# A change to a kernel

A Trainium2 kernel in Tile for eight cores. Each change is traced through the code before it is run; then its result is given, and at the end why.

## The inputs

From the reference program:

~~~python
kernel_name = 'mk_flamingo_gated_d1_seqx_r4_3d1d4a'
~~~

The reference program's inputs, by name, type and shape, before any split over the cores:

~~~text
x: bfloat16 [8, 512, 256]
ctx_1024: bfloat16 [8, 512, 256]
g_xattn: bfloat16 [1]
g_ffn: bfloat16 [1]
L0_xattn_w_q: bfloat16 [256, 256]
L0_xattn_b_q: bfloat16 [256]
L0_xattn_w_k: bfloat16 [256, 256]
L0_xattn_b_k: bfloat16 [256]
L0_xattn_w_v: bfloat16 [256, 256]
L0_xattn_b_v: bfloat16 [256]
L0_xattn_w_o: bfloat16 [256, 256]
L0_xattn_b_o: bfloat16 [256]
L0_ffn_gate_w: bfloat16 [8, 256]
L0_ffn_expert_w: bfloat16 [8, 256, 256]
~~~

## The kernel

This version passes the check below.

~~~python
import numpy as np
import ml_dtypes
import concourse.bass as bass
import concourse.tile as tile
from concourse import mybir
from concourse.libnrt import (
    PhysicalAddress,
    get_dma_mask_from_physical,
    logical_to_physical_core_id,
)
BF = mybir.dt.bfloat16
F32 = mybir.dt.float32
ALU = mybir.AluOpType
ACT = mybir.ActivationFunctionType
AX = mybir.AxisListType
ET = mybir.EngineType
BIG = -1.0e30
def input_shard_spec():
    return {
        "x": (("core_a", "core_b", "hbm"), None, None),
        "ctx_1024": (("core_a", "core_b", "hbm"), None, None),
    }
def _constants():
    ident = np.eye(128, dtype=np.float32)
    maskl = np.zeros((128, 2, 2, 64), np.float32)
    maskr = np.zeros((128, 2, 64), np.float32)
    for r in range(128):
        for half in range(2):
            k = 32 * half + r % 32
            maskl[r, half, :, k] = 1.0
            maskr[r, half, :k] = BIG
    par = np.zeros((128, 2), np.float32)
    for r in range(128):
        par[r, (r // 16) % 2] = 1.0
    sel = np.zeros((128, 8, 128), np.float32)
    for e in range(8):
        sel[e, e, :] = 1.0
    parts = [ident, maskl.reshape(128, 256), maskr.reshape(128, 128), np.full((128, 64), 1 / 128.0, np.float32), sel.reshape(128, 1024), par]
    return np.concatenate(parts, axis=1).astype(ml_dtypes.bfloat16)
def kernel(tc, ins, outs):
    nc = tc.nc
    out = outs[0]
    groups = [list(range(8))]
    table = nc.inline_tensor(_constants(), name="consts_tab")
    with (
        tc.sbuf_pool(name="const", bufs=1) as cp,
        tc.sbuf_pool(name="work", bufs=2) as wp,
        tc.sbuf_pool(name="pp", bufs=6) as pp,
        tc.psum_pool(name="ps", bufs=4) as ps_s,
        tc.psum_pool(name="po", bufs=1) as ps_o,
        tc.psum_pool(name="pm", bufs=1) as ps_m,
    ):
        nct = 128 + 256 + 128 + 64 + 1024 + 2
        consts = cp.tile([128, nct], BF, name="consts")
        x_sb = cp.tile([128, 4, 256], BF, name="x_sb")
        c_sb = cp.tile([128, 4, 256], BF, name="c_sb")
        nc.sync.dma_start(out=x_sb[:], in_=ins["x"][0].rearrange("(j p) d -> p j d", p=128))
        nc.scalar.dma_start(out=c_sb[:], in_=ins["ctx_1024"][0].rearrange("(j p) d -> p j d", p=128))
        nc.sync.dma_start(out=consts[:], in_=table[:])
        w_sb = {}
        for i, n in enumerate(("w_q", "w_k", "w_v", "w_o")):
            t = cp.tile([128, 2, 256], BF, name="sb_" + n)
            eng = (nc.scalar, nc.sync)[i % 2]
            eng.dma_start(out=t[:], in_=ins["L0_xattn_" + n][:].rearrange("(c p) n -> p c n", p=128))
            w_sb[n] = t
        bqk = cp.tile([128, 2, 2], BF, name="bqk")
        nc.gpsimd.dma_start(out=bqk[:, 0, :], in_=ins["L0_xattn_b_q"][:].rearrange("(c p) -> p c", p=128))
        nc.gpsimd.dma_start(out=bqk[:, 1, :], in_=ins["L0_xattn_b_k"][:].rearrange("(c p) -> p c", p=128))
        bvo = cp.tile([128, 2, 256], BF, name="bvo")
        nc.gpsimd.dma_start(out=bvo[:, 0, :], in_=ins["L0_xattn_b_v"][:].partition_broadcast(128))
        nc.gpsimd.dma_start(out=bvo[:, 1, :], in_=ins["L0_xattn_b_o"][:].partition_broadcast(128))
        gg = cp.tile([128, 2], BF, name="gg")
        nc.gpsimd.dma_start(out=gg[:, 0:1], in_=ins["g_xattn"][:].partition_broadcast(128))
        nc.gpsimd.dma_start(out=gg[:, 1:2], in_=ins["g_ffn"][:].partition_broadcast(128))
        gw = cp.tile([8, 256], BF, name="gw")
        nc.gpsimd.dma_start(out=gw[:], in_=ins["L0_ffn_gate_w"][:])
        we = cp.tile([128, 8, 2, 256], BF, name="we")
        for e in range(0, 8, 2):
            nc.sync.dma_start(out=we[:, e : e + 2], in_=ins["L0_ffn_expert_w"][e : e + 2].rearrange("e (c p) h -> p e c h", p=128))
        o = 0
        ident = consts[:, o : o + 128]; o += 128
        maskl = consts[:, o : o + 256].rearrange("p (a k) -> p a k", a=2); o += 256
        maskr = consts[:, o : o + 128].rearrange("p (a k) -> p a k", a=2); o += 128
        c128 = consts[:, o : o + 64]; o += 64
        sel = consts[:, o : o + 1024].rearrange("p (e m) -> p e m", e=8); o += 1024
        par = consts[:, o : o + 2]
        nc.scalar.preload_act_table_set("natural_log_exp_and_others")
        bqkf = cp.tile([128, 2, 2], F32, name="bqkf")
        nc.vector.tensor_copy(out=bqkf[:], in_=bqk[:])
        parf = cp.tile([128, 2], F32, name="parf")
        nc.vector.tensor_copy(out=parf[:], in_=par)
        epsc = cp.tile([128, 1], F32, name="epsc")
        nc.vector.memset(epsc[:], 1e-5)
        tg = cp.tile([128, 2], F32, name="tg")
        nc.scalar.activation(out=tg[:], in_=gg[:], func=ACT.Exp, scale=2.0)
        nc.vector.tensor_scalar(out=tg[:], in0=tg[:], scalar1=1.0, scalar2=None, op0=ALU.add)
        nc.vector.reciprocal(out=tg[:], in_=tg[:])
        nc.vector.tensor_scalar(out=tg[:], in0=tg[:], scalar1=-2.0, scalar2=1.0, op0=ALU.mult, op1=ALU.add)
        wvp = cp.tile([128, 2, 2, 8, 2, 16], BF, name="wvp")
        bvp = cp.tile([128, 2, 8, 2, 16], BF, name="bvp")
        nc.gpsimd.memset(wvp[:], 0.0)
        nc.gpsimd.memset(bvp[:], 0.0)
        for pr in range(2):
            nc.gpsimd.tensor_copy(
                out=wvp[:, :, pr, :, pr, :],
                in_=w_sb["w_v"][:].rearrange("p c (a b d) -> p c a b d", a=8, b=2)[:, :, :, pr, :],
            )
            nc.gpsimd.tensor_copy(
                out=bvp[:, pr, :, pr, :],
                in_=bvo[:, 0, :].rearrange("p (a b d) -> p a b d", a=8, b=2)[:, :, pr, :],
            )
        xb = cp.tile([128, 4, 256], F32, name="xb")
        tbo = cp.tile([128, 256], F32, name="tbo")
        nc.gpsimd.tensor_scalar(out=tbo[:], in0=bvo[:, 1, :], scalar1=tg[:, 0:1], scalar2=None, op0=ALU.mult)
        for j in range(4):
            nc.gpsimd.tensor_tensor(out=xb[:, j, :], in0=x_sb[:, j, :], in1=tbo[:], op=ALU.add)
        def layer_norm_stats(src, n, tag):
            mv = wp.tile([128, n, 2], F32, name="mv" + tag)
            for j in range(n):
                st = wp.tile([128, 6], F32, name="st" + tag)
                nc.vector.bn_stats(out=st[:], in_=src[j])
                nc.vector.bn_aggr(out=mv[:, j, :], in_=st[:])
            rs = wp.tile([128, n], F32, name="rs" + tag)
            nc.scalar.activation(out=rs[:], in_=mv[:, :, 1], func=ACT.Ln, bias=epsc[:])
            nc.scalar.activation(out=rs[:], in_=rs[:], func=ACT.Exp, scale=-0.5)
            return mv, rs
        def transpose8(src, dst):
            pt = ps_m.tile([128, 2, 512], BF, name="pt")
            for j in range(4):
                for kc in range(2):
                    nc.tensor.transpose(pt[:, kc, 128 * j : 128 * j + 128], src[:, j, 128 * kc : 128 * kc + 128], ident)
            nc.scalar.copy(out=dst[:], in_=pt[:])
        cT = cp.tile([128, 2, 512], BF, name="cT")
        transpose8(c_sb, cT)
        mv, rs = layer_norm_stats([x_sb[:, j, :] for j in range(4)], 4, "a")
        xn = cp.tile([128, 4, 256], BF, name="xn")
        for j in range(4):
            nc.vector.tensor_scalar(out=xn[:, j, :], in0=x_sb[:, j, :], scalar1=mv[:, j, 0:1], scalar2=rs[:, j : j + 1], op0=ALU.subtract, op1=ALU.mult)
        xT = cp.tile([128, 2, 512], BF, name="xT")
        transpose8(xn, xT)
        QT, KT2 = [], []
        for hc in range(2):
            pk = ps_s.tile([128, 512], F32, name="s")
            for kc in range(2):
                nc.tensor.matmul(pk[:], lhsT=w_sb["w_k"][:, kc, 128 * hc : 128 * hc + 128], rhs=cT[:, kc, :], start=kc == 0, stop=kc == 1)
            kt = cp.tile([128, 512], BF, name=f"kt{hc}")
            nc.scalar.activation(out=kt[:], in_=pk[:], func=ACT.Identity, bias=bqkf[:, 1, hc : hc + 1])
            k2 = cp.tile([128, 8, 2, 64], BF, name=f"k2{hc}")
            for pr in range(2):
                nc.vector.tensor_scalar(out=k2[:, :, pr, :], in0=kt[:].rearrange("p (c k) -> p c k", c=8), scalar1=parf[:, pr : pr + 1], scalar2=None, op0=ALU.mult)
            KT2.append(k2)
        for hc in range(2):
            pq = ps_s.tile([128, 512], F32, name="s")
            for kc in range(2):
                nc.tensor.matmul(pq[:], lhsT=w_sb["w_q"][:, kc, 128 * hc : 128 * hc + 128], rhs=xT[:, kc, :], start=kc == 0, stop=kc == 1)
            q = cp.tile([128, 512], BF, name=f"q{hc}")
            nc.vector.tensor_scalar(out=q[:], in0=pq[:], scalar1=bqkf[:, 0, hc : hc + 1], scalar2=None, op0=ALU.add)
            QT.append(q)
        gwT = cp.tile([128, 2, 8], BF, name="gwT")
        pg = ps_m.tile([128, 2, 8], BF, name="pt")
        for kc in range(2):
            nc.tensor.transpose(pg[:, kc, :], gw[:, 128 * kc : 128 * kc + 128], ident[0:8, 0:8])
        nc.vector.tensor_copy(out=gwT[:], in_=pg[:])
        weT = cp.tile([128, 8, 2, 256], BF, name="weT")
        def expert_transpose(e):
            pt = ps_m.tile([128, 2, 256], BF, name="pt")
            for hc in range(2):
                for fc in range(2):
                    nc.tensor.transpose(pt[:, hc, 128 * fc : 128 * fc + 128], we[:, e, fc, 128 * hc : 128 * hc + 128], ident)
            nc.vector.tensor_copy(out=weT[:, e], in_=pt[:])
        res = cp.tile([128, 4, 256], BF, name="res")
        recv = cp.tile([128, 8, 4, 256], BF, name="recv")
        coll = tc.collective(replica_groups=groups, shared_outs=[recv[:]], sems=4)
        cc = coll.__enter__()
        O = [ps_o.tile([128, 512], F32, name=f"o{hc}") for hc in range(2)]
        def attend(c):
            n = 512 - 64 * c
            pv = ps_m.tile([128, 256], F32, name="pv")
            for pr in range(2):
                dst = pv[64 * pr : 64 * pr + 64, :]
                for kc in range(2):
                    nc.tensor.matmul(dst, lhsT=cT[:, kc, 64 * c : 64 * c + 64], rhs=wvp[:, kc, pr], start=kc == 0, stop=False)
                nc.tensor.matmul(dst, lhsT=c128, rhs=bvp[:, pr], start=False, stop=True)
            z = wp.tile([128, 8], F32, name="z")
            P = []
            for hc in range(2):
                for p in range(4):
                    r = slice(32 * p, 32 * p + 32)
                    s = ps_s.tile([128, 512], F32, name="s")
                    nc.tensor.matmul(s[:, 0:n], lhsT=KT2[hc][r, c], rhs=QT[hc][r, 64 * c :], start=True, stop=False)
                    for half in range(2):
                        nc.tensor.matmul(s[:, 0:64], lhsT=maskl[r, half, :], rhs=maskr[r, half, :], start=False, stop=half == 1)
                    pe = pp.tile([128, 512], BF, name="pe", bufs=18)
                    nc.scalar.activation(out=pe[:, 0:n], in_=s[:, 0:n], func=ACT.Exp, scale=0.25, accum_out=z[:, 4 * hc + p : 4 * hc + p + 1])
                    P.append(pe)
            rz = wp.tile([128, 8], F32, name="rz")
            nc.vector.reciprocal(out=rz[:], in_=z[:])
            vp = wp.tile([128, 8, 32], BF, name="vp")
            nc.vector.tensor_tensor(out=vp[:], in0=pv[:].rearrange("p (a d) -> p a d", a=8), in1=rz[:].unsqueeze(2).broadcast_to([128, 8, 32]), op=ALU.mult)
            for hc in range(2):
                for p in range(4):
                    r = slice(32 * p, 32 * p + 32)
                    nc.tensor.matmul(O[hc][r, 64 * c :], lhsT=vp[:, 4 * hc + p, :], rhs=P[4 * hc + p][:, 0:n], start=c == 0, stop=c == 7, skip_group_check=True, tile_position=(0, 32 * p))
        def finish(j):
            tsl = slice(128 * j, 128 * j + 128)
            ot = wp.tile([128, 2, 128], BF, name="ot")
            for hc in range(2):
                nc.vector.tensor_copy(out=ot[:, hc, :], in_=O[hc][:, tsl])
            pa = ps_m.tile([128, 256], F32, name="pv")
            for hc in range(2):
                nc.tensor.matmul(pa[:], lhsT=ot[:, hc, :], rhs=w_sb["w_o"][:, hc, :], start=hc == 0, stop=hc == 1)
            x1 = wp.tile([128, 256], F32, name="x1")
            nc.vector.scalar_tensor_tensor(out=x1[:], in0=pa[:], scalar=tg[:, 0:1], in1=xb[:, j, :], op0=ALU.mult, op1=ALU.add)
            mv, rs = layer_norm_stats([x1[:]], 1, "b")
            y = wp.tile([128, 256], BF, name="y")
            nc.vector.tensor_scalar(out=y[:], in0=x1[:], scalar1=mv[:, 0, 0:1], scalar2=rs[:, 0:1], op0=ALU.subtract, op1=ALU.mult)
            py = ps_m.tile([128, 2, 128], BF, name="pt")
            for kc in range(2):
                nc.tensor.transpose(py[:, kc, :], y[:, 128 * kc : 128 * kc + 128], ident)
            yT = wp.tile([128, 2, 128], BF, name="yT")
            nc.vector.tensor_copy(out=yT[:], in_=py[:])
            psc = ps_m.tile([128, 8], F32, name="pt")
            for kc in range(2):
                nc.tensor.matmul(psc[:], lhsT=yT[:, kc, :], rhs=gwT[:, kc, :], start=kc == 0, stop=kc == 1)
            sc = wp.tile([128, 8], F32, name="sc")
            nc.vector.tensor_copy(out=sc[:], in_=psc[:])
            mx = wp.tile([128, 1], F32, name="mx")
            nc.vector.tensor_reduce(out=mx[:], in_=sc[:], axis=AX.X, op=ALU.max)
            oh = wp.tile([128, 8], BF, name="oh")
            nc.vector.tensor_scalar(out=oh[:], in0=sc[:], scalar1=mx[:, 0:1], scalar2=None, op0=ALU.is_ge)
            pot = ps_m.tile([8, 128], BF, name="pt")
            nc.tensor.transpose(pot[:], oh[:], ident)
            ohT = wp.tile([8, 128], BF, name="ohT")
            nc.vector.tensor_copy(out=ohT[:], in_=pot[:])
            ym = wp.tile([128, 8, 2, 128], BF, name="ym")
            for half in range(2):
                pb = ps_m.tile([128, 4, 128], F32, name="pt")
                for e in range(4):
                    nc.tensor.matmul(pb[:, e, :], lhsT=sel[0:8, 4 * half + e, :], rhs=ohT[:], start=True, stop=True)
                ob = wp.tile([128, 4, 128], BF, name="ob")
                nc.scalar.copy(out=ob[:], in_=pb[:])
                for kc in range(2):
                    nc.vector.tensor_tensor(
                        out=ym[:, 4 * half : 4 * half + 4, kc, :],
                        in0=ob[:],
                        in1=yT[:, kc, :].unsqueeze(1).broadcast_to([128, 4, 128]),
                        op=ALU.mult,
                    )
            pf = ps_m.tile([128, 256], F32, name="pv")
            for e in range(8):
                for kc in range(2):
                    nc.tensor.matmul(pf[:], lhsT=ym[:, e, kc, :], rhs=weT[:, e, kc, :], start=e == 0 and kc == 0, stop=False, skip_group_check=True)
            for kc in range(2):
                nc.tensor.matmul(pf[:, 128 * kc : 128 * kc + 128], lhsT=yT[:, kc, :], rhs=ident, start=False, stop=True, skip_group_check=True)
            nc.vector.scalar_tensor_tensor(out=res[:, j, :], in0=pf[:], scalar=tg[:, 1:2], in1=x1[:], op0=ALU.mult, op1=ALU.add)
        def send(j):
            for arm in tc.SwitchCoreId([ET.Pool], n=128):
                rank = arm.logical % 8
                root = logical_to_physical_core_id(arm.logical - rank, arm.node_id_4, trn_type="TRN2")
                if rank:
                    pa = PhysicalAddress.from_phys(root, node_id=arm.node_id_4)
                    cc.remote_dma(
                        recv[:, rank, j, :],
                        res[:, j, :],
                        remote_sem=cc.sems[j],
                        pid=pa.pnc,
                        routing_id=pa.rid,
                        dma_engine_mask=get_dma_mask_from_physical(int(arm) % 128, root),
                    )
                else:
                    cc.wait_entry_barrier(synchronizes=[recv[:]])
                    inc = 0
                    for r in range(1, 8):
                        src = logical_to_physical_core_id(arm.logical + r, arm.node_id_4, trn_type="TRN2")
                        inc += bin(get_dma_mask_from_physical(src, int(arm) % 128)).count("1")
                    cc.wait_inc(cc.sems[j], inc, acquire=[recv[:]])
                    dst = out[:].rearrange("b (j p) d -> j p b d", p=128)[j]
                    nc.gpsimd.dma_start(out=dst[:, 1:8, :], in_=recv[:, 1:8, j, :])
                    nc.gpsimd.dma_start(out=dst[:, 0, :], in_=res[:, j, :])
        for c in range(8):
            attend(c)
            if c == 1:
                for e in range(8):
                    expert_transpose(e)
            if c % 2 == 1:
                finish(c // 2)
                send(c // 2)
        coll.__exit__(None, None, None)
~~~

## The check

Each version is built for the chip and then run in the instruction-level simulator with its race detector on. The run must end, and the outputs must be finite and agree with the reference within bounds. A version can fail by a data race, a semaphore race, a deadlock, NaN or inf, wrong values, a read of memory that it has not written, or a refusal by the build. The simulator fills memory that was never written with NaN and refuses most reads of bytes that still belong to an earlier tile. Tile gives a tile its slot at its first write; tiles of one tag take their slots in the order in which the code first writes them, while other ready work may be reordered; a deadlock over slots is found when the kernel is built.

## Change 1, to the kernel above

~~~diff
--- before.py
+++ after.py
@@ -21,7 +21,6 @@
         "ctx_1024": (("core_a", "core_b", "hbm"), None, None),
     }
 def _constants():
-    ident = np.eye(128, dtype=np.float32)
     maskl = np.zeros((128, 2, 2, 64), np.float32)
     maskr = np.zeros((128, 2, 64), np.float32)
     for r in range(128):
@@ -30,229 +29,310 @@
             maskl[r, half, :, k] = 1.0
             maskr[r, half, :k] = BIG
     par = np.zeros((128, 2), np.float32)
+    pm = np.zeros((128, 2), np.float32)
     for r in range(128):
         par[r, (r // 16) % 2] = 1.0
-    sel = np.zeros((128, 8, 128), np.float32)
-    for e in range(8):
-        sel[e, e, :] = 1.0
-    parts = [ident, maskl.reshape(128, 256), maskr.reshape(128, 128), np.full((128, 64), 1 / 128.0, np.float32), sel.reshape(128, 1024), par]
+        pm[r, r // 64] = 1.0
+    rev = np.broadcast_to(8.0 - np.arange(8, dtype=np.float32), (128, 8))
+    parts = [maskl.reshape(128, 256), maskr.reshape(128, 128), np.full((128, 128), 1 / 128.0, np.float32), rev, pm, par]
     return np.concatenate(parts, axis=1).astype(ml_dtypes.bfloat16)
 def kernel(tc, ins, outs):
     nc = tc.nc
     out = outs[0]
     groups = [list(range(8))]
-    table = nc.inline_tensor(_constants(), name="consts_tab")
+    consts_np = _constants()
+    nct = consts_np.shape[1]
+    table = nc.inline_tensor(consts_np, name="consts_tab")
+    pe, act, dve, pool, sp = nc.tensor, nc.scalar, nc.vector, nc.gpsimd, nc.sync
     with (
         tc.sbuf_pool(name="const", bufs=1) as cp,
         tc.sbuf_pool(name="work", bufs=2) as wp,
-        tc.sbuf_pool(name="pp", bufs=6) as pp,
+        tc.sbuf_pool(name="pp", bufs=18) as pp,
         tc.psum_pool(name="ps", bufs=4) as ps_s,
         tc.psum_pool(name="po", bufs=1) as ps_o,
         tc.psum_pool(name="pm", bufs=1) as ps_m,
+        tc.manual_schedule(engines={ET.PE, ET.Activation, ET.DVE, ET.Pool, ET.SP}),
     ):
-        nct = 128 + 256 + 128 + 64 + 1024 + 2
+        ident = cp.tile([128, 128], BF, name="ident")
+        pool.memset(ident[:], 1.0)
+        pool.affine_select(out=ident[:], in_=ident[:], pattern=[[-1, 128]], compare_op=ALU.is_equal, fill=0.0, base=0, channel_multiplier=1)
+        epsc = cp.tile([128, 1], F32, name="epsc")
+        dve.memset(epsc[:], 1e-5)
         consts = cp.tile([128, nct], BF, name="consts")
         x_sb = cp.tile([128, 4, 256], BF, name="x_sb")
         c_sb = cp.tile([128, 4, 256], BF, name="c_sb")
-        nc.sync.dma_start(out=x_sb[:], in_=ins["x"][0].rearrange("(j p) d -> p j d", p=128))
-        nc.scalar.dma_start(out=c_sb[:], in_=ins["ctx_1024"][0].rearrange("(j p) d -> p j d", p=128))
-        nc.sync.dma_start(out=consts[:], in_=table[:])
+        sp.dma_start(out=x_sb[:], in_=ins["x"][0].rearrange("(j p) d -> p j d", p=128))
+        act.dma_start(out=c_sb[:], in_=ins["ctx_1024"][0].rearrange("(j p) d -> p j d", p=128))
         w_sb = {}
-        for i, n in enumerate(("w_q", "w_k", "w_v", "w_o")):
+        for n, eng in (("w_q", sp), ("w_k", act), ("w_v", sp)):
             t = cp.tile([128, 2, 256], BF, name="sb_" + n)
-            eng = (nc.scalar, nc.sync)[i % 2]
             eng.dma_start(out=t[:], in_=ins["L0_xattn_" + n][:].rearrange("(c p) n -> p c n", p=128))
             w_sb[n] = t
+        act.preload_act_table_set("natural_log_exp_and_others")
+        sp.dma_start(out=consts[:], in_=table[:])
+        wo = cp.tile([128, 2, 256], BF, name="sb_w_o")
+        sp.dma_start(out=wo[:], in_=ins["L0_xattn_w_o"][:].rearrange("(c p) n -> p c n", p=128))
         bqk = cp.tile([128, 2, 2], BF, name="bqk")
-        nc.gpsimd.dma_start(out=bqk[:, 0, :], in_=ins["L0_xattn_b_q"][:].rearrange("(c p) -> p c", p=128))
-        nc.gpsimd.dma_start(out=bqk[:, 1, :], in_=ins["L0_xattn_b_k"][:].rearrange("(c p) -> p c", p=128))
+        pool.dma_start(out=bqk[:, 1, :], in_=ins["L0_xattn_b_k"][:].rearrange("(c p) -> p c", p=128))
+        pool.dma_start(out=bqk[:, 0, :], in_=ins["L0_xattn_b_q"][:].rearrange("(c p) -> p c", p=128))
         bvo = cp.tile([128, 2, 256], BF, name="bvo")
-        nc.gpsimd.dma_start(out=bvo[:, 0, :], in_=ins["L0_xattn_b_v"][:].partition_broadcast(128))
-        nc.gpsimd.dma_start(out=bvo[:, 1, :], in_=ins["L0_xattn_b_o"][:].partition_broadcast(128))
+        pool.dma_start(out=bvo[:, 0, :], in_=ins["L0_xattn_b_v"][:].partition_broadcast(128))
+        pool.dma_start(out=bvo[:, 1, :], in_=ins["L0_xattn_b_o"][:].partition_broadcast(128))
         gg = cp.tile([128, 2], BF, name="gg")
-        nc.gpsimd.dma_start(out=gg[:, 0:1], in_=ins["g_xattn"][:].partition_broadcast(128))
-        nc.gpsimd.dma_start(out=gg[:, 1:2], in_=ins["g_ffn"][:].partition_broadcast(128))
+        pool.dma_start(out=gg[:, 0:1], in_=ins["g_xattn"][:].partition_broadcast(128))
+        pool.dma_start(out=gg[:, 1:2], in_=ins["g_ffn"][:].partition_broadcast(128))
         gw = cp.tile([8, 256], BF, name="gw")
-        nc.gpsimd.dma_start(out=gw[:], in_=ins["L0_ffn_gate_w"][:])
+        pool.dma_start(out=gw[:], in_=ins["L0_ffn_gate_w"][:])
         we = cp.tile([128, 8, 2, 256], BF, name="we")
         for e in range(0, 8, 2):
-            nc.sync.dma_start(out=we[:, e : e + 2], in_=ins["L0_ffn_expert_w"][e : e + 2].rearrange("e (c p) h -> p e c h", p=128))
+            sp.dma_start(out=we[:, e : e + 2], in_=ins["L0_ffn_expert_w"][e : e + 2].rearrange("e (c p) h -> p e c h", p=128))
         o = 0
-        ident = consts[:, o : o + 128]; o += 128
         maskl = consts[:, o : o + 256].rearrange("p (a k) -> p a k", a=2); o += 256
         maskr = consts[:, o : o + 128].rearrange("p (a k) -> p a k", a=2); o += 128
-        c128 = consts[:, o : o + 64]; o += 64
-        sel = consts[:, o : o + 1024].rearrange("p (e m) -> p e m", e=8); o += 1024
-        par = consts[:, o : o + 2]
-        nc.scalar.preload_act_table_set("natural_log_exp_and_others")
+        c128 = consts[:, o : o + 128]; o += 128
+        rev = consts[:, o : o + 8]; o += 8
+        pmask = consts[:, o : o + 2]; o += 2
+        par = consts[:, o : o + 2]; o += 2
+        warm = ps_m.tile([128, 512], F32, name="m2")
+        for i in range(24):
+            pe.matmul(warm[:, 0:128], lhsT=ident[:], rhs=ident[:], start=True, stop=True)
+        mv = cp.tile([128, 4, 2], F32, name="mva")
+        rs = cp.tile([128, 4], F32, name="rsa")
+        for j in range(4):
+            st = wp.tile([128, 6], F32, name="st")
+            dve.bn_stats(out=st[:], in_=x_sb[:, j, :])
+            dve.bn_aggr(out=mv[:, j, :], in_=st[:])
+        cT = cp.tile([128, 2, 512], BF, name="cT")
+        xT = cp.tile([128, 2, 512], BF, name="xT")
+        def transpose8(src, tag):
+            pt = ps_s.tile([128, 2, 512], BF, name="s")
+            for kc in range(2):
+                for j in range(4):
+                    pe.transpose(pt[:, kc, 128 * j : 128 * j + 128], src[:, j, 128 * kc : 128 * kc + 128], ident[:])
+            return pt
+        pt = transpose8(c_sb, "c")
+        act.copy(out=cT[:, 0, :], in_=pt[:, 0, :])
+        act.activation(out=rs[:], in_=mv[:, :, 1], func=ACT.Ln, bias=epsc[:])
+        act.activation(out=rs[:], in_=rs[:], func=ACT.Exp, scale=-0.5)
+        dve.tensor_copy(out=cT[:, 1, :], in_=pt[:, 1, :])
+        cT2 = cp.tile([128, 2, 8, 2, 64], BF, name="cT2")
+        for kc in range(2):
+            pool.tensor_copy(out=cT2[:, kc], in_=cT[:, kc, :].rearrange("p (c k) -> p c k", c=8).unsqueeze(2).broadcast_to([128, 8, 2, 64]))
+        nmr = cp.tile([128, 1], F32, name="nmr")
+        xn = cp.tile([128, 4, 256], BF, name="xn")
         bqkf = cp.tile([128, 2, 2], F32, name="bqkf")
-        nc.vector.tensor_copy(out=bqkf[:], in_=bqk[:])
+        dve.tensor_copy(out=bqkf[:], in_=bqk[:])
         parf = cp.tile([128, 2], F32, name="parf")
-        nc.vector.tensor_copy(out=parf[:], in_=par)
-        epsc = cp.tile([128, 1], F32, name="epsc")
-        nc.vector.memset(epsc[:], 1e-5)
-        tg = cp.tile([128, 2], F32, name="tg")
-        nc.scalar.activation(out=tg[:], in_=gg[:], func=ACT.Exp, scale=2.0)
-        nc.vector.tensor_scalar(out=tg[:], in0=tg[:], scalar1=1.0, scalar2=None, op0=ALU.add)
-        nc.vector.reciprocal(out=tg[:], in_=tg[:])
-        nc.vector.tensor_scalar(out=tg[:], in0=tg[:], scalar1=-2.0, scalar2=1.0, op0=ALU.mult, op1=ALU.add)
-        wvp = cp.tile([128, 2, 2, 8, 2, 16], BF, name="wvp")
-        bvp = cp.tile([128, 2, 8, 2, 16], BF, name="bvp")
-        nc.gpsimd.memset(wvp[:], 0.0)
-        nc.gpsimd.memset(bvp[:], 0.0)
-        for pr in range(2):
-            nc.gpsimd.tensor_copy(
-                out=wvp[:, :, pr, :, pr, :],
-                in_=w_sb["w_v"][:].rearrange("p c (a b d) -> p c a b d", a=8, b=2)[:, :, :, pr, :],
-            )
-            nc.gpsimd.tensor_copy(
-                out=bvp[:, pr, :, pr, :],
-                in_=bvo[:, 0, :].rearrange("p (a b d) -> p a b d", a=8, b=2)[:, :, pr, :],
-            )
-        xb = cp.tile([128, 4, 256], F32, name="xb")
-        tbo = cp.tile([128, 256], F32, name="tbo")
-        nc.gpsimd.tensor_scalar(out=tbo[:], in0=bvo[:, 1, :], scalar1=tg[:, 0:1], scalar2=None, op0=ALU.mult)
-        for j in range(4):
-            nc.gpsimd.tensor_tensor(out=xb[:, j, :], in0=x_sb[:, j, :], in1=tbo[:], op=ALU.add)
-        def layer_norm_stats(src, n, tag):
-            mv = wp.tile([128, n, 2], F32, name="mv" + tag)
-            for j in range(n):
-                st = wp.tile([128, 6], F32, name="st" + tag)
-                nc.vector.bn_stats(out=st[:], in_=src[j])
-                nc.vector.bn_aggr(out=mv[:, j, :], in_=st[:])
-            rs = wp.tile([128, n], F32, name="rs" + tag)
-            nc.scalar.activation(out=rs[:], in_=mv[:, :, 1], func=ACT.Ln, bias=epsc[:])
-            nc.scalar.activation(out=rs[:], in_=rs[:], func=ACT.Exp, scale=-0.5)
-            return mv, rs
-        def transpose8(src, dst):
-            pt = ps_m.tile([128, 2, 512], BF, name="pt")
-            for j in range(4):
-                for kc in range(2):
-                    nc.tensor.transpose(pt[:, kc, 128 * j : 128 * j + 128], src[:, j, 128 * kc : 128 * kc + 128], ident)
-            nc.scalar.copy(out=dst[:], in_=pt[:])
-        cT = cp.tile([128, 2, 512], BF, name="cT")
-        transpose8(c_sb, cT)
-        mv, rs = layer_norm_stats([x_sb[:, j, :] for j in range(4)], 4, "a")
-        xn = cp.tile([128, 4, 256], BF, name="xn")
-        for j in range(4):
-            nc.vector.tensor_scalar(out=xn[:, j, :], in0=x_sb[:, j, :], scalar1=mv[:, j, 0:1], scalar2=rs[:, j : j + 1], op0=ALU.subtract, op1=ALU.mult)
-        xT = cp.tile([128, 2, 512], BF, name="xT")
-        transpose8(xn, xT)
-        QT, KT2 = [], []
+        dve.tensor_scalar(out=nmr[:], in0=mv[:, 3, 0:1], scalar1=rs[:, 3:4], scalar2=-1.0, op0=ALU.mult, op1=ALU.mult)
+        for j in range(3):
+            dve.tensor_scalar(out=xn[:, j, :], in0=x_sb[:, j, :], scalar1=mv[:, j, 0:1], scalar2=rs[:, j : j + 1], op0=ALU.subtract, op1=ALU.mult)
+        act.activation(out=xn[:, 3, :], in_=x_sb[:, 3, :], func=ACT.Identity, scale=rs[:, 3:4], bias=nmr[:])
+        dve.tensor_copy(out=parf[:], in_=par)
+        QT, KT2, kts = [], [], []
         for hc in range(2):
             pk = ps_s.tile([128, 512], F32, name="s")
             for kc in range(2):
-                nc.tensor.matmul(pk[:], lhsT=w_sb["w_k"][:, kc, 128 * hc : 128 * hc + 128], rhs=cT[:, kc, :], start=kc == 0, stop=kc == 1)
+                pe.matmul(pk[:], lhsT=w_sb["w_k"][:, kc, 128 * hc : 128 * hc + 128], rhs=cT[:, kc, :], start=kc == 0, stop=kc == 1)
             kt = cp.tile([128, 512], BF, name=f"kt{hc}")
-            nc.scalar.activation(out=kt[:], in_=pk[:], func=ACT.Identity, bias=bqkf[:, 1, hc : hc + 1])
-            k2 = cp.tile([128, 8, 2, 64], BF, name=f"k2{hc}")
+            act.activation(out=kt[:], in_=pk[:], func=ACT.Identity, bias=bqkf[:, 1, hc : hc + 1])
+            kts.append(kt)
+            KT2.append(cp.tile([128, 8, 2, 64], BF, name=f"k2{hc}"))
+        def mask_keys(hc, c0, c1):
             for pr in range(2):
-                nc.vector.tensor_scalar(out=k2[:, :, pr, :], in0=kt[:].rearrange("p (c k) -> p c k", c=8), scalar1=parf[:, pr : pr + 1], scalar2=None, op0=ALU.mult)
-            KT2.append(k2)
+                dve.tensor_scalar(out=KT2[hc][:, c0:c1, pr, :], in0=kts[hc][:].rearrange("p (c k) -> p c k", c=8)[:, c0:c1], scalar1=parf[:, pr : pr + 1], scalar2=None, op0=ALU.mult)
+        pt = transpose8(xn, "x")
+        act.copy(out=xT[:, 0, :], in_=pt[:, 0, :])
+        dve.tensor_copy(out=xT[:, 1, :], in_=pt[:, 1, :])
+        mask_keys(0, 0, 2)
+        mask_keys(1, 0, 2)
         for hc in range(2):
             pq = ps_s.tile([128, 512], F32, name="s")
             for kc in range(2):
-                nc.tensor.matmul(pq[:], lhsT=w_sb["w_q"][:, kc, 128 * hc : 128 * hc + 128], rhs=xT[:, kc, :], start=kc == 0, stop=kc == 1)
+                pe.matmul(pq[:], lhsT=w_sb["w_q"][:, kc, 128 * hc : 128 * hc + 128], rhs=xT[:, kc, :], start=kc == 0, stop=kc == 1)
             q = cp.tile([128, 512], BF, name=f"q{hc}")
-            nc.vector.tensor_scalar(out=q[:], in0=pq[:], scalar1=bqkf[:, 0, hc : hc + 1], scalar2=None, op0=ALU.add)
+            if hc == 0:
+                act.activation(out=q[:], in_=pq[:], func=ACT.Identity, bias=bqkf[:, 0, hc : hc + 1])
+            else:
+                dve.tensor_scalar(out=q[:], in0=pq[:], scalar1=bqkf[:, 0, hc : hc + 1], scalar2=None, op0=ALU.add)
             QT.append(q)
+        mask_keys(0, 2, 8)
+        mask_keys(1, 2, 8)
+        tg = cp.tile([128, 2], F32, name="tg")
+        act.activation(out=tg[:], in_=gg[:], func=ACT.Exp, scale=2.0)
+        dve.tensor_scalar(out=tg[:], in0=tg[:], scalar1=1.0, scalar2=None, op0=ALU.add)
+        dve.reciprocal(out=tg[:], in_=tg[:])
+        dve.tensor_scalar(out=tg[:], in0=tg[:], scalar1=-2.0, scalar2=1.0, op0=ALU.mult, op1=ALU.add)
+        woc = cp.tile([128, 2, 256], BF, name="woc")
+        mvw = cp.tile([128, 3, 2], F32, name="mvw")
+        for i in range(3):
+            st = wp.tile([128, 6], F32, name="st")
+            dve.bn_stats(out=st[:], in_=wo[:, i, :] if i < 2 else bvo[:, 1, :])
+            dve.bn_aggr(out=mvw[:, i, :], in_=st[:])
+        for i in range(2):
+            dve.tensor_scalar(out=woc[:, i, :], in0=wo[:, i, :], scalar1=mvw[:, i, 0:1], scalar2=tg[:, 0:1], op0=ALU.subtract, op1=ALU.mult)
+        tbo = cp.tile([128, 256], F32, name="tbo")
+        tboc = cp.tile([128, 256], F32, name="tboc")
+        pool.tensor_scalar(out=tbo[:], in0=bvo[:, 1, :], scalar1=tg[:, 0:1], scalar2=None, op0=ALU.mult)
+        pool.tensor_scalar(out=tboc[:], in0=bvo[:, 1, :], scalar1=mvw[:, 2, 0:1], scalar2=tg[:, 0:1], op0=ALU.subtract, op1=ALU.mult)
+        xb = cp.tile([128, 4, 256], F32, name="xb")
+        xbc = cp.tile([128, 4, 256], BF, name="xbc")
+        for j in range(4):
+            pool.tensor_tensor(out=xb[:, j, :], in0=x_sb[:, j, :], in1=tbo[:], op=ALU.add)
+            xt = wp.tile([128, 256], F32, name="xt")
+            pool.tensor_scalar(out=xt[:], in0=x_sb[:, j, :], scalar1=mv[:, j, 0:1], scalar2=None, op0=ALU.subtract)
+            pool.tensor_tensor(out=xbc[:, j, :], in0=xt[:], in1=tboc[:], op=ALU.add)
+        weT = cp.tile([128, 4, 2, 2, 256], BF, name="weT")
+        xbcT = cp.tile([128, 2, 512], BF, name="xbcT")
         gwT = cp.tile([128, 2, 8], BF, name="gwT")
-        pg = ps_m.tile([128, 2, 8], BF, name="pt")
-        for kc in range(2):
-            nc.tensor.transpose(pg[:, kc, :], gw[:, 128 * kc : 128 * kc + 128], ident[0:8, 0:8])
-        nc.vector.tensor_copy(out=gwT[:], in_=pg[:])
-        weT = cp.tile([128, 8, 2, 256], BF, name="weT")
+        wog = cp.tile([128, 2, 8], BF, name="wog")
+        wocT = cp.tile([128, 2, 256], BF, name="wocT")
         def expert_transpose(e):
-            pt = ps_m.tile([128, 2, 256], BF, name="pt")
+            pt = ps_m.tile([128, 2, 256], BF, name="m2")
+            for kc in range(2):
+                for fc in range(2):
+                    pe.transpose(pt[:, kc, 128 * fc : 128 * fc + 128], we[:, e, fc, 128 * kc : 128 * kc + 128], ident[:])
+            dve.tensor_copy(out=weT[:, e % 4, :, e // 4, :], in_=pt[:])
+        def prep_gate():
+            pg = ps_m.tile([128, 2, 8], BF, name="m2")
+            for kc in range(2):
+                pe.transpose(pg[:, kc, :], gw[:, 128 * kc : 128 * kc + 128], ident[0:8, 0:8])
+            dve.tensor_copy(out=gwT[:], in_=pg[:])
+        def prep_wo():
+            pw = ps_m.tile([128, 2, 256], BF, name="m2")
+            for fc in range(2):
+                for hc in range(2):
+                    pe.transpose(pw[:, fc, 128 * hc : 128 * hc + 128], woc[:, hc, 128 * fc : 128 * fc + 128], ident[:])
+            dve.tensor_copy(out=wocT[:], in_=pw[:])
+        def prep_wog():
+            pg = ps_m.tile([128, 2, 8], F32, name="m2")
             for hc in range(2):
                 for fc in range(2):
-                    nc.tensor.transpose(pt[:, hc, 128 * fc : 128 * fc + 128], we[:, e, fc, 128 * hc : 128 * hc + 128], ident)
-            nc.vector.tensor_copy(out=weT[:, e], in_=pt[:])
+                    pe.matmul(pg[:, hc, :], lhsT=wocT[:, fc, 128 * hc : 128 * hc + 128], rhs=gwT[:, fc, :], start=fc == 0, stop=fc == 1)
+            dve.tensor_copy(out=wog[:], in_=pg[:])
+        def prep_xbc(half):
+            px = ps_m.tile([128, 2, 256], BF, name="m2")
+            for kc in range(2):
+                for jj in range(2):
+                    pe.transpose(px[:, kc, 128 * jj : 128 * jj + 128], xbc[:, 2 * half + jj, 128 * kc : 128 * kc + 128], ident[:])
+            dve.tensor_copy(out=xbcT[:, :, 256 * half : 256 * half + 256], in_=px[:])
         res = cp.tile([128, 4, 256], BF, name="res")
         recv = cp.tile([128, 8, 4, 256], BF, name="recv")
         coll = tc.collective(replica_groups=groups, shared_outs=[recv[:]], sems=4)
         cc = coll.__enter__()
         O = [ps_o.tile([128, 512], F32, name=f"o{hc}") for hc in range(2)]
-        def attend(c):
+        S, P, Z, PV, VP = {}, {}, {}, {}, {}
+        def values(c):
+            PV[c] = ps_m.tile([128, 256], F32, name="m1")
+            for kc in range(2):
+                pe.matmul(PV[c][:], lhsT=cT2[:, kc, c, :, :].rearrange("p a k -> p (a k)"), rhs=w_sb["w_v"][:, kc, :], start=kc == 0, stop=False)
+            pe.matmul(PV[c][:], lhsT=c128, rhs=bvo[:, 0, :], start=False, stop=True)
+        def qk(c, g):
             n = 512 - 64 * c
-            pv = ps_m.tile([128, 256], F32, name="pv")
-            for pr in range(2):
-                dst = pv[64 * pr : 64 * pr + 64, :]
-                for kc in range(2):
-                    nc.tensor.matmul(dst, lhsT=cT[:, kc, 64 * c : 64 * c + 64], rhs=wvp[:, kc, pr], start=kc == 0, stop=False)
-                nc.tensor.matmul(dst, lhsT=c128, rhs=bvp[:, pr], start=False, stop=True)
-            z = wp.tile([128, 8], F32, name="z")
-            P = []
+            hc = g // 2
+            ps = [2 * (g % 2), 2 * (g % 2) + 1]
+            for p in ps:
+                S[p] = ps_s.tile([128, 512], F32, name="s")
+            for p in ps:
+                r = slice(32 * p, 32 * p + 32)
+                pe.matmul(S[p][:, 0:n], lhsT=KT2[hc][r, c], rhs=QT[hc][r, 64 * c :], start=True, stop=False)
+            for half in range(2):
+                for p in ps:
+                    r = slice(32 * p, 32 * p + 32)
+                    pe.matmul(S[p][:, 0:64], lhsT=maskl[r, half, :], rhs=maskr[r, half, :], start=False, stop=half == 1)
+            if g == 0:
+                Z[c] = wp.tile([128, 8], F32, name="z")
+            for p in ps:
+                i = 4 * hc + p
+                P[c, i] = pp.tile([128, 512], BF, name="pe")
+                act.activation(out=P[c, i][:, 0:n], in_=S[p][:, 0:n], func=ACT.Exp, scale=0.25, accum_out=Z[c][:, i : i + 1])
+        def scale_values(c):
+            rz = wp.tile([128, 8], F32, name="rz")
+            dve.reciprocal(out=rz[:], in_=Z[c][:])
+            rzm = wp.tile([128, 8, 2], F32, name="rzm")
+            dve.tensor_tensor(out=rzm[:], in0=rz[:].unsqueeze(2).broadcast_to([128, 8, 2]), in1=pmask.unsqueeze(1).broadcast_to([128, 8, 2]), op=ALU.mult)
+            VP[c] = wp.tile([128, 8, 32], BF, name="vp")
+            dve.tensor_tensor(out=VP[c][:].rearrange("p a (b d) -> p (a b) d", b=2), in0=PV[c][:].rearrange("p (a d) -> p a d", d=16), in1=rzm[:].rearrange("p a b -> p (a b)").unsqueeze(2).broadcast_to([128, 16, 16]), op=ALU.mult)
+        def av(c, hc):
+            n = 512 - 64 * c
+            for p in range(4):
+                r = slice(32 * p, 32 * p + 32)
+                pe.matmul(O[hc][r, 64 * c :], lhsT=VP[c][:, 4 * hc + p, :], rhs=P[c, 4 * hc + p][:, 0:n], start=c == 0, stop=c == 7, skip_group_check=True, tile_position=(0, 32 * p))
+        T = {}
+        def f_evac(j):
+            tsl = slice(128 * j, 128 * j + 128)
+            T["ot"] = wp.tile([128, 2, 128], BF, name="ot")
             for hc in range(2):
-                for p in range(4):
-                    r = slice(32 * p, 32 * p + 32)
-                    s = ps_s.tile([128, 512], F32, name="s")
-                    nc.tensor.matmul(s[:, 0:n], lhsT=KT2[hc][r, c], rhs=QT[hc][r, 64 * c :], start=True, stop=False)
-                    for half in range(2):
-                        nc.tensor.matmul(s[:, 0:64], lhsT=maskl[r, half, :], rhs=maskr[r, half, :], start=False, stop=half == 1)
-                    pe = pp.tile([128, 512], BF, name="pe", bufs=18)
-                    nc.scalar.activation(out=pe[:, 0:n], in_=s[:, 0:n], func=ACT.Exp, scale=0.25, accum_out=z[:, 4 * hc + p : 4 * hc + p + 1])
-                    P.append(pe)
-            rz = wp.tile([128, 8], F32, name="rz")
-            nc.vector.reciprocal(out=rz[:], in_=z[:])
-            vp = wp.tile([128, 8, 32], BF, name="vp")
-            nc.vector.tensor_tensor(out=vp[:], in0=pv[:].rearrange("p (a d) -> p a d", a=8), in1=rz[:].unsqueeze(2).broadcast_to([128, 8, 32]), op=ALU.mult)
+                dve.tensor_copy(out=T["ot"][:, hc, :], in_=O[hc][:, tsl])
+        def f_proj(j, pool_, tag, ptag):
+            tsl = slice(128 * j, 128 * j + 128)
+            ot = T["ot"]
+            T["sc"] = ps_m.tile([128, 8], F32, name="m1") if ptag is None else ps_s.tile([128, 8], F32, name=ptag)
+            T["pa"] = pool_.tile([128, 2, 256], F32, name=tag)
             for hc in range(2):
-                for p in range(4):
-                    r = slice(32 * p, 32 * p + 32)
-                    nc.tensor.matmul(O[hc][r, 64 * c :], lhsT=vp[:, 4 * hc + p, :], rhs=P[4 * hc + p][:, 0:n], start=c == 0, stop=c == 7, skip_group_check=True, tile_position=(0, 32 * p))
-        def finish(j):
+                pe.matmul(T["sc"][:], lhsT=ot[:, hc, :], rhs=wog[:, hc, :], start=hc == 0, stop=False)
+            for kc in range(2):
+                pe.matmul(T["sc"][:], lhsT=xbcT[:, kc, tsl], rhs=gwT[:, kc, :], start=False, stop=kc == 1)
+            for fc in range(2):
+                for hc in range(2):
+                    pe.matmul(T["pa"][:, 1, 128 * fc : 128 * fc + 128], lhsT=woc[:, hc, 128 * fc : 128 * fc + 128], rhs=ot[:, hc, :], start=hc == 0, stop=hc == 1)
+            for hc in range(2):
+                pe.matmul(T["pa"][:, 0, :], lhsT=ot[:, hc, :], rhs=wo[:, hc, :], start=hc == 0, stop=hc == 1)
+        def f_gate(j):
             tsl = slice(128 * j, 128 * j + 128)
-            ot = wp.tile([128, 2, 128], BF, name="ot")
-            for hc in range(2):
-                nc.vector.tensor_copy(out=ot[:, hc, :], in_=O[hc][:, tsl])
-            pa = ps_m.tile([128, 256], F32, name="pv")
-            for hc in range(2):
-                nc.tensor.matmul(pa[:], lhsT=ot[:, hc, :], rhs=w_sb["w_o"][:, hc, :], start=hc == 0, stop=hc == 1)
+            mx = wp.tile([128, 1], F32, name="mx")
+            dve.tensor_reduce(out=mx[:], in_=T["sc"][:], axis=AX.X, op=ALU.max)
+            key = wp.tile([128, 8], F32, name="key")
+            dve.scalar_tensor_tensor(out=key[:], in0=T["sc"][:], scalar=mx[:, 0:1], in1=rev, op0=ALU.is_ge, op1=ALU.mult)
+            km = wp.tile([128, 1], F32, name="km")
+            dve.tensor_reduce(out=km[:], in_=key[:], axis=AX.X, op=ALU.max)
+            oh = wp.tile([128, 8], BF, name="oh")
+            dve.tensor_scalar(out=oh[:], in0=rev, scalar1=km[:, 0:1], scalar2=None, op0=ALU.is_equal)
+            mb = wp.tile([128, 4], BF, name="mb")
+            dve.tensor_tensor(out=mb[:], in0=oh[:, 0:4], in1=oh[:, 4:8], op=ALU.add)
+            xcT = wp.tile([128, 2, 128], BF, name="xcT")
+            dve.tensor_tensor(out=xcT[:], in0=T["pa"][:, 1, :].rearrange("p (c t) -> p c t", c=2), in1=xbcT[:, :, tsl], op=ALU.add)
             x1 = wp.tile([128, 256], F32, name="x1")
-            nc.vector.scalar_tensor_tensor(out=x1[:], in0=pa[:], scalar=tg[:, 0:1], in1=xb[:, j, :], op0=ALU.mult, op1=ALU.add)
-            mv, rs = layer_norm_stats([x1[:]], 1, "b")
-            y = wp.tile([128, 256], BF, name="y")
-            nc.vector.tensor_scalar(out=y[:], in0=x1[:], scalar1=mv[:, 0, 0:1], scalar2=rs[:, 0:1], op0=ALU.subtract, op1=ALU.mult)
-            py = ps_m.tile([128, 2, 128], BF, name="pt")
-            for kc in range(2):
-                nc.tensor.transpose(py[:, kc, :], y[:, 128 * kc : 128 * kc + 128], ident)
-            yT = wp.tile([128, 2, 128], BF, name="yT")
-            nc.vector.tensor_copy(out=yT[:], in_=py[:])
-            psc = ps_m.tile([128, 8], F32, name="pt")
-            for kc in range(2):
-                nc.tensor.matmul(psc[:], lhsT=yT[:, kc, :], rhs=gwT[:, kc, :], start=kc == 0, stop=kc == 1)
-            sc = wp.tile([128, 8], F32, name="sc")
-            nc.vector.tensor_copy(out=sc[:], in_=psc[:])
-            mx = wp.tile([128, 1], F32, name="mx")
-            nc.vector.tensor_reduce(out=mx[:], in_=sc[:], axis=AX.X, op=ALU.max)
-            oh = wp.tile([128, 8], BF, name="oh")
-            nc.vector.tensor_scalar(out=oh[:], in0=sc[:], scalar1=mx[:, 0:1], scalar2=None, op0=ALU.is_ge)
-            pot = ps_m.tile([8, 128], BF, name="pt")
-            nc.tensor.transpose(pot[:], oh[:], ident)
-            ohT = wp.tile([8, 128], BF, name="ohT")
-            nc.vector.tensor_copy(out=ohT[:], in_=pot[:])
-            ym = wp.tile([128, 8, 2, 128], BF, name="ym")
-            for half in range(2):
-                pb = ps_m.tile([128, 4, 128], F32, name="pt")
-                for e in range(4):
-                    nc.tensor.matmul(pb[:, e, :], lhsT=sel[0:8, 4 * half + e, :], rhs=ohT[:], start=True, stop=True)
-                ob = wp.tile([128, 4, 128], BF, name="ob")
-                nc.scalar.copy(out=ob[:], in_=pb[:])
-                for kc in range(2):
-                    nc.vector.tensor_tensor(
-                        out=ym[:, 4 * half : 4 * half + 4, kc, :],
-                        in0=ob[:],
-                        in1=yT[:, kc, :].unsqueeze(1).broadcast_to([128, 4, 128]),
-                        op=ALU.mult,
-                    )
-            pf = ps_m.tile([128, 256], F32, name="pv")
-            for e in range(8):
-                for kc in range(2):
-                    nc.tensor.matmul(pf[:], lhsT=ym[:, e, kc, :], rhs=weT[:, e, kc, :], start=e == 0 and kc == 0, stop=False, skip_group_check=True)
-            for kc in range(2):
-                nc.tensor.matmul(pf[:, 128 * kc : 128 * kc + 128], lhsT=yT[:, kc, :], rhs=ident, start=False, stop=True, skip_group_check=True)
-            nc.vector.scalar_tensor_tensor(out=res[:, j, :], in0=pf[:], scalar=tg[:, 1:2], in1=x1[:], op0=ALU.mult, op1=ALU.add)
+            dve.scalar_tensor_tensor(out=x1[:], in0=T["pa"][:, 0, :], scalar=tg[:, 0:1], in1=xb[:, j, :], op0=ALU.mult, op1=ALU.add)
+            T["km"], T["mb"], T["xcT"], T["x1"] = km, mb, xcT, x1
+        def f_bcast(j, pool_, tag):
+            T["pb"] = pool_.tile([128, 4, 128], F32, name=tag)
+            for b in range(4):
+                pe.matmul(T["pb"][:, b, :], lhsT=T["mb"][:, b : b + 1].broadcast_to([128, 128]), rhs=ident[:], start=True, stop=True)
+        def f_stats(j):
+            st = wp.tile([128, 6], F32, name="st")
+            dve.bn_stats(out=st[:], in_=T["x1"][:])
+            m2 = wp.tile([128, 2], F32, name="m2v")
+            dve.bn_aggr(out=m2[:], in_=st[:])
+            r = wp.tile([128, 1], F32, name="r")
+            act.activation(out=r[:], in_=m2[:, 1:2], func=ACT.Ln, bias=epsc[:])
+            act.activation(out=r[:], in_=r[:], func=ACT.Exp, scale=-0.5)
+            s = wp.tile([128, 4], F32, name="s4")
+            pool.tensor_scalar(out=s[:, 0:1], in0=r[:], scalar1=tg[:, 1:2], scalar2=None, op0=ALU.mult)
+            pool.tensor_scalar(out=s[:, 1:2], in0=s[:, 0:1], scalar1=1.0, scalar2=None, op0=ALU.add)
+            pool.tensor_scalar(out=s[:, 2:3], in0=s[:, 0:1], scalar1=m2[:, 0:1], scalar2=-1.0, op0=ALU.mult, op1=ALU.mult)
+            sa = wp.tile([128, 2], F32, name="sa")
+            pool.tensor_scalar(out=sa[:, 0:1], in0=T["km"][:], scalar1=4.5, scalar2=s[:, 0:1], op0=ALU.is_ge, op1=ALU.mult)
+            pool.tensor_tensor(out=sa[:, 1:2], in0=s[:, 0:1], in1=sa[:, 0:1], op=ALU.subtract)
+            xy = wp.tile([128, 256], F32, name="xy")
+            pool.tensor_scalar(out=xy[:], in0=T["x1"][:], scalar1=s[:, 1:2], scalar2=s[:, 2:3], op0=ALU.mult, op1=ALU.add)
+            T["sa"], T["xy"] = sa, xy
+        def f_mask(j):
+            ob = wp.tile([128, 4, 128], BF, name="ob")
+            act.copy(out=ob[:], in_=T["pb"][:])
+            ym = wp.tile([128, 2, 4, 128], BF, name="ym")
+            for kc in range(2):
+                dve.tensor_tensor(out=ym[:, kc], in0=ob[:], in1=T["xcT"][:, kc, :].unsqueeze(1).broadcast_to([128, 4, 128]), op=ALU.mult)
+            T["ym"] = ym
+        def f_moe(j, part, pool_, tag):
+            if part == 0:
+                T["pu"] = pool_.tile([128, 2, 256], F32, name=tag)
+            kc, b0 = part // 2, 2 * (part % 2)
+            for b in (b0, b0 + 1):
+                pe.matmul(T["pu"][:], lhsT=T["ym"][:, kc, b, :], rhs=weT[:, b, kc], start=kc == 0 and b == 0, stop=kc == 1 and b == 3)
+        def f_out(j):
+            t = wp.tile([128, 256], F32, name="t")
+            dve.scalar_tensor_tensor(out=t[:], in0=T["pu"][:, 0, :], scalar=T["sa"][:, 0:1], in1=T["xy"][:], op0=ALU.mult, op1=ALU.add)
+            dve.scalar_tensor_tensor(out=res[:, j, :], in0=T["pu"][:, 1, :], scalar=T["sa"][:, 1:2], in1=t[:], op0=ALU.mult, op1=ALU.add)
         def send(j):
             for arm in tc.SwitchCoreId([ET.Pool], n=128):
                 rank = arm.logical % 8
@@ -275,14 +355,58 @@
                         inc += bin(get_dma_mask_from_physical(src, int(arm) % 128)).count("1")
                     cc.wait_inc(cc.sems[j], inc, acquire=[recv[:]])
                     dst = out[:].rearrange("b (j p) d -> j p b d", p=128)[j]
-                    nc.gpsimd.dma_start(out=dst[:, 1:8, :], in_=recv[:, 1:8, j, :])
-                    nc.gpsimd.dma_start(out=dst[:, 0, :], in_=res[:, j, :])
+                    pool.dma_start(out=dst[:, 1:8, :], in_=recv[:, 1:8, j, :])
+            sp.dma_start(out=out[0, 128 * j : 128 * j + 128, :], in_=res[:, j, :])
+        fill = {}
+        def at(c, g, f, *a):
+            fill.setdefault((c, g), []).append(lambda: f(*a))
+        values(0)
+        at(0, 0, prep_gate)
+        for i in range(8):
+            at(0 if i < 3 else 1, i + 1 if i < 3 else (i - 3) % 4, expert_transpose, i)
+        at(1, 2, prep_wo); at(1, 3, prep_wog)
+        at(1, 3, prep_xbc, 0); at(2, 0, prep_xbc, 1)
+        for c in range(7):
+            at(c + 1, 0, scale_values, c)
+            at(c + 1, 1, av, c, 0)
+            at(c + 1, 1, av, c, 1)
+            at(c + 1, 1, values, c + 1)
+        for j in range(3):
+            c = 2 * j + 2
+            at(c, 2, f_evac, j)
+            at(c, 2, f_proj, j, ps_m, "m2", None) if False else None
+            at(c, 3, f_proj, j, ps_m, "m2", None)
+            at(c, 3, f_gate, j)
+            at(c + 1, 0, f_bcast, j, ps_m, "m2")
+            at(c + 1, 0, f_stats, j)
+            at(c + 1, 1, f_mask, j)
+            at(c + 1, 2, f_moe, j, 0, ps_m, "m2")
+            at(c + 1, 3, f_moe, j, 1, ps_m, "m2")
+            if c + 2 < 8:
+                at(c + 2, 0, f_moe, j, 2, ps_m, "m2")
+                at(c + 2, 1, f_moe, j, 3, ps_m, "m2")
+                at(c + 2, 1, f_out, j)
+                at(c + 2, 1, send, j)
         for c in range(8):
-            attend(c)
-            if c == 1:
-                for e in range(8):
-                    expert_transpose(e)
-            if c % 2 == 1:
-                finish(c // 2)
-                send(c // 2)
+            for g in range(4):
+                qk(c, g)
+                for f in fill.get((c, g), []):
+                    f()
+        f_moe(2, 2, ps_m, "m2")
+        f_moe(2, 3, ps_m, "m2")
+        f_out(2)
+        send(2)
+        scale_values(7)
+        av(7, 0)
+        av(7, 1)
+        f_evac(3)
+        f_proj(3, ps_s, "s", "s")
+        f_gate(3)
+        f_bcast(3, ps_s, "s")
+        f_stats(3)
+        f_mask(3)
+        for i in range(4):
+            f_moe(3, i, ps_s, "s")
+        f_out(3)
+        send(3)
         coll.__exit__(None, None, None)
~~~

### Trace

1. Hunks in order.
 - `_constants`: drops `ident` and `sel`, adds `rev` and `pm`, widens the 1/128 block to 128 columns. `nct` now comes from the array shape.
 - Setup: pool `pp` gets `bufs=18`. `tc.manual_schedule(engines={PE, Activation, DVE, Pool, SP})` is added. `ident` is built on Pool. DMA queues are rearranged, and `wo` is loaded apart.
 - Prologue: 24 warm matmuls into tag `m2`; `transpose8` now uses tag `s`; new tiles `cT2`, `nmr`, `woc`, `tboc`, `xbc`, `xbcT`, `wog`, `wocT`; `wvp` and `bvp` are removed.
 - Attention split into `values` (tag `m1`), `qk` (tag `s`, `pe`), `scale_values`, `av`.
 - Finish split into `f_evac`, `f_proj` (`m1` or `s` for `sc`, `m2` or `s` for `pa`), `f_gate`, `f_bcast`, `f_stats`, `f_mask`, `f_moe`, `f_out`.
 - `send`: batch 0 of `out` is now written by an SP DMA outside the arm.
 - Driver: a `fill` table keyed by `(c, g)`, then a tail for tile j=3.

2. Constants. Widths are 256 + 128 + 128 + 8 + 2 + 2 = 524, and the slices step 256, 128, 128, 8, 2, 2 in the same order as `parts`: `rev, pm, par`. `pmask` reads `pm` and `par` reads `par`. 1/128, 1 to 8, 0 and 1 are exact in bf16. This closes.

3. PSUM banks. Tag `s`: the largest tile is [128,2,512] BF = 2048 B, or [128,2,256] F32 = 2048 B, one bank each, times 4. `o0` and `o1` take 2. `m1` is [128,256] F32 = 1 bank; `m2` is at most [128,512] F32 = 1 bank. Total 4 + 2 + 2 = 8 banks, all of PSUM. So `m1` and `m2` have exactly one slot each (`name="pm", bufs=1`).

4. Operand legality. Pool's `cT2` copy reads `cT`, which is SBUF; `pool.tensor_scalar` in `f_stats` reads `T["km"]`, `r`, `m2`, `T["x1"]`, all SBUF. Does any Pool instruction touch PSUM, which the Trainium skill forbids? None of the added ones does. Does a DVE instruction take two PSUM tensors? `scale_values` has `PV[c]` against `rzm` (SBUF); `xcT` has `pa` against `xbcT`; `f_out` has `pu` against SBUF. Closed.

5. Accumulation in shared banks. `pa` has three groups in one bank: columns 256:384, 384:512, then 0:256. Each ends before the next `start`, so clearing the bits of the bank loses no partial sum. `pb` has four single-matmul groups. `pu` runs start at kc 0, b 0 and stop at kc 1, b 3 across four parts, with nothing else in its bank. Closed.

6. Prologue order. Does an in-order engine wait on a later instruction of its own? ACT does the `cT` copy, then `rs` (needs DVE `bn_aggr`, which DVE issues first), then `xn[:,3]` (needs `nmr`, issued on DVE after `rs`), then `kt`, whose `bqkf` DVE writes before `nmr`. PE does the c transposes, `pk`, the x transposes, `pq`. Tag `s` is taken by c, k0, k1, x, q0, q1; q0 needs the c slot, whose readers are the two `cT` copies already issued. No cycle.

7. `m2` over time. Warm matmuls, `pg`, expert tiles 0 to 7, `pw`, `pg`, `px` all have their DVE reader issued directly after. For j=0: `pa` at (2,3), read in `f_gate` at (2,3); `pb` at (3,0), read by `f_mask` at (3,1); `pu` from (3,2) to (4,1), read by `f_out` at (4,1). The next `pa` is at (4,3). No two overlap in program order. Closed. The line `at(c, 2, f_proj, ...) if False else None` registers nothing.

8. `m1` over time. `at(c + 1, 1, values, c + 1)` puts `values(2)` at (2,1), and `at(c + 1, 0, scale_values, c)` puts its only reader, `scale_values(2)`, at (3,0). Who else takes `m1`? `at(c, 3, f_proj, j, ps_m, "m2", None)` with j=0, c=2 runs at (2,3) and executes `T["sc"] = ps_m.tile([128, 8], F32, name="m1") if ptag is None`. Here `ptag` is `None`, so the tile has tag `m1` in `ps_m`, with one slot.

9. First trips of that tag: `values(0)` writes PV[0]; (1,0) reads it; (1,1) writes PV[1]; (2,0) reads it; (2,1) writes PV[2]. At (2,3) PE's first matmul into `T["sc"]` needs the `m1` slot, which PV[2] holds until its last accessor, the DVE multiply `in0=PV[c][:]` in `scale_values(2)`, has finished.

10. Can DVE reach that multiply first? With DVE under the manual schedule, its order is the written one. At (2,3), after `f_proj(0)`, comes `f_gate(0)`, whose first instruction is `dve.tensor_reduce(out=mx[:], in_=T["sc"][:], ...)`. `scale_values(2)` comes at (3,0), after it. So DVE waits at `tensor_reduce` for the PE matmuls into `sc`; those wait for the `m1` slot; the slot waits for `scale_values(2)`, behind `tensor_reduce` on DVE. That is a cycle: PE `sc` → DVE `scale_values(2)` → DVE `tensor_reduce` → PE `sc`.

11. Could reordering break the cycle? DVE and PE are both listed in `manual_schedule`, so the written order is what runs. Even if DVE's `reciprocal` and multiply could move ahead, `sc` is still written before PV[2]'s last read is traced, and nothing in the code asks for such a move. The same shape returns at c=4 (PV[4] held from (4,1) to (5,0), `sc` at (4,3)) and c=6.

12. Tail: `f_proj(3, ps_s, "s", "s")` uses `s` for both `sc` and `pa`; `scale_values(7)` is already issued. No cycle there.

13. `send`: `sp.dma_start(out=out[0, ...])` now runs on every core, not only on the root. Whether the other cores' `out` is their own memory is not printed. The root's Pool DMA writes `dst[:, 1:8, :]`, disjoint from batch 0. Nothing certain follows.

14. Weighing. Constants, banks, operands and `m2` hold. The `m1` slot is asked for by `sc` while PV[2] is unread, and the read sits behind `sc`'s own reader on DVE. This is fixed by the written order and met when slots are assigned at the build, ahead of any simulation. The forecast is a deadlock over the slot of tag `m1`.

Verdict before the run: it deadlocks (chance of passing: 4 in 100).

### Result

The version deadlocked.

~~~text
concourse.bass_interp.DeadlockException: Deadlock detected!
Tile m1_577 (needed by I-579, InstMatmult from kernel.py::272) is waiting for a slot of tag 'm1' (without tag= or offset=, a tile's tag is its name) of pool 'pm' (bufs=1); all of that tag's slots are held by m1_546.
If the tiles on a line above must be live at the same time, raise bufs= for their tag or give some of them another tag.
Core 0, ins I-580, InstMatmult from kernel.py::272 deadlocked waiting for instruction I-579, InstMatmult from kernel.py::272 to start in instruction I-580
Core 0, ins I-581, InstMatmult from kernel.py::274 deadlocked waiting for instruction I-580, InstMatmult from kernel.py::272 to start in instruction I-581
Core 0, ins I-582, InstMatmult from kernel.py::274 deadlocked waiting for instruction I-581, InstMatmult from kernel.py::274 to start in instruction I-582
Core 0, ins I-583, InstMatmult from kernel.py::277 deadlocked waiting for instruction I-582, InstMatmult from kernel.py::274 to start in instruction I-583
Core 0, ins I-584, InstMatmult from kernel.py::277 deadlocked waiting for instruction I-583, InstMatmult from kernel.py::277 to start in instruction I-584
Core 0, ins I-585, InstMatmult from kernel.py::277 deadlocked waiting for instruction I-584, InstMatmult from kernel.py::277 to start in instruction I-585
Core 0, ins I-587, InstMatmult from kernel.py::279 deadlocked waiting for instruction I-584, InstMatmult from kernel.py::277 to start in instruction I-587
Core 0, ins I-587, InstMatmult from kernel.py::279 deadlocked waiting for instruction I-586, InstMatmult from kernels/tile_own_1
~~~

## Trying a fix

Steps 8 to 10 found this: `m1_577`, needed by I-579, is the `sc` tile of `f_proj`, and `m1_546` is the unread `PV[2]`. A repair must give `sc` another slot; tag `s` has four, and one argument covers j = 0, 1 and 2.

~~~diff
--- before.py
+++ after.py
@@ -376,5 +376,5 @@
             at(c, 2, f_evac, j)
             at(c, 2, f_proj, j, ps_m, "m2", None) if False else None
-            at(c, 3, f_proj, j, ps_m, "m2", None)
+            at(c, 3, f_proj, j, ps_m, "m2", "s")
             at(c, 3, f_gate, j)
             at(c + 1, 0, f_bcast, j, ps_m, "m2")
~~~

Tag `m1` then holds only `PV`, each read before the next `values`. Every earlier `s` tile has its `Exp` issued before `sc` needs a slot, and `f_gate` reads `sc` before `qk` of the next step takes more. The bank total stays 8. What remains is what the deadlock hid: the centred bf16 scores may choose another expert, and every core now writes batch 0 of `out`. Neither looks certain to fail, so a pass is likely. Chance of passing: 83 in 100.

The patched version passed the check.

The pass confirms that giving `sc` a slot of tag `s` cures the fault: the cycle over `m1` is gone. The bf16 scores and SP's writes also passed, tested only together; the patched version was not run on a chip. Its cost is that `sc` takes one of the four slots through which `qk` rotates until `f_gate` has read it. The try's "A repair must give `sc` another slot" is too strict: by the written order, writing `values` of an even step after that step's `f_gate` would also break the cycle, though that was not run. The forecast's "Every earlier `s` tile has its `Exp` issued" is loose to the point of false: the prologue's are read by copies, `Identity` activations and a `tensor_scalar`.

## Why change 1 failed

A tag has as many slots as its `bufs`, and a slot is free only after its tile's last access. That `m1` has one slot comes from the pool line and the message. Before the change, `attend(c)` wrote `pv` and read it in the `vp` multiply before `finish` took another `pv` tile, and the scores `psc` had tag `pt`; for these two tags, each tile's last read was written ahead of the next tile of its tag.

On a chip. The build stops while the instructions are being ordered, so no program exists and nothing reaches a chip.

The trace in hindsight. The forecast was right. Steps 8 to 10 decided it. The result settles that the build does not reorder its way out, which step 11 argued from the `manual_schedule` line. Step 11's sentence that begins "Even if" gives no further reason: the slot waits for the last read to finish, wherever that read is written, so a multiply that ran ahead of `tensor_reduce` would have freed it. Step 7 is false where it says that the warm matmuls have a DVE reader: nothing reads `warm`. Its list is also not in written order, since expert tile 7 comes at (1,0) and tile 6 at (1,3), after `prep_wo` at (1,2). Neither slip touches the forecast, because `m2` plays no part in the cycle. Step 13 left open whether the other cores' `out` is their own memory; the patched version keeps that line and passes the simulator, which shows no race or wrong value from it and does not print whose memory it is.

To carry over. When a kernel is software-pipelined under a manual schedule, list for each tag the first writes and last accesses of its tiles in written order. With n slots, a tile's first write may need the slot of a tile written n places earlier. Check that no chain of data waits, slot waits (of other tags too), the order of first writes within a tag and engine order makes that earlier tile's last access wait for the new tile's first write. Here the chain ran through a reader of the new tile that came first on the same engine.
